# A change to a kernel

A Trainium2 kernel in raw Bass. Each change is traced through the code before it is run; then its result is given, and at the end why.

## The inputs

The reference program's inputs, by name, type and shape:

~~~text
x: float32 [4, 128, 64, 64]
L0_conv_g_w: float32 [64, 128]
L0_conv_g_b: float32 [64]
L0_conv_theta_w: float32 [64, 128]
L0_conv_theta_b: float32 [64]
L0_conv_phi_w: float32 [64, 128]
L0_conv_phi_b: float32 [64]
L0_conv_W_w: float32 [128, 64]
L0_conv_W_b: float32 [128]
L1_conv_Wq: float32 [128, 128]
L1_conv_bq: float32 [128]
L1_conv_Wk: float32 [128, 128]
L1_conv_bk: float32 [128]
L1_conv_Wv: float32 [128, 128]
L1_conv_bv: float32 [128]
~~~

## The kernel

This version passes the check below. Parts that the changes do not touch are left out, as marked.

~~~python
from contextlib import ExitStack
import concourse.bass as bass
from concourse import mybir
ALU = mybir.AluOpType
ACT = mybir.ActivationFunctionType
AX = mybir.AxisListType
F32 = mybir.dt.float32
F32R = mybir.dt.float32r
P = 128
QB = 512
KT = 128
TPG = 2
GC = TPG * QB
SUB = QB // P
P_BUFS = 8
# ... lines 16 to 19 left out
LAG = 3
# ... lines 21 to 39 left out
PHI_AT, G_AT = (11, 9), (13, 12)
OPEN_PHI_AT, OPEN_G_AT = 2, 4
K_AT, V_AT = 11, 11
MOVES_AT = ({6: 0, 8: 1, 10: 2, 12: 3, 14: 4}, {1: 5, 3: 6, 5: 7})
NEXT_Q_AT, NEXT_Q_AT_PAIRS = 14, 15
DIAG_AT = 14
ROW_AT = 15
K_LO_AT = 12
# ... lines 48 to 54 stand in the diff
SENT = tuple(range(4, 16))
ZERO_AT = 14
class Stage:
    def __init__(self, t, layer, b, keys, prev=None, prev_nth=None, prev_b=None, prepares=None, made=None,
                 made_keys=None, prepared_before=None, nxt=None, opening=False, late_values=False):
        self.t, self.layer, self.b, self.keys = t, layer, b, keys
        self.prev, self.prev_nth, self.prev_b = prev, prev_nth, prev_b
        self.prepares, self.made, self.made_keys = prepares, made, made_keys
        self.prepared_before, self.nxt = prepared_before, nxt
        self.opening, self.late_values = opening, late_values
class Step:
    def __init__(self, stage, i, i_known, blocks):
        self.stage, self.layer, self.b, self.i, self.i_known = stage, stage.layer, stage.b, i, i_known
        self.parity = i_known % 2
        self.g = stage.t * blocks + i
        self.nth = self.b * blocks + i
# ... lines 71 to 75 left out
        last = i_known == blocks - 1
# ... lines 77 to 80 left out
        self.ends = self.nxt is None
        self.joins = self.layer == 1 and self.prev == 1 and len(WHOLE[self.b]) == 1
# ... lines 83 to 92 left out
CONST_PARTS = (("wt_theta", P), ("wt_phi", P), ("wt_g", P // 2), ("vec", 8), ("g_bias", 2),
               ("wt_out", P), ("wt_q", P), ("wk", P), ("wt_v", P), ("idt", P))
FIRST_CONSTS = 5
def build(nc, x, consts, out):
    B, C, N = x.shape
    IC = P // 2
    assert C == P and 2 * IC == P and N % (2 * QB) == 0
    BLOCKS = N // QB
    TILES = N // KT
    GROUPS = TILES // TPG
    PIECES = SUB * BLOCKS
    PAIRS = PIECES // 2
    HALF = QB // 2
    assert all(GROUPS == len(a) and sum(a) == PIECES for a in PIECES_AT)
    assert BLOCKS == 8 and LAG == 3 and GROUPS == 2 * P_BUFS
    assert all(sum(len(a) for a in places) == PAIRS for places in (PAIRS_AT, PAIRS_BEHIND_1))
    ADDS = len(ADDED_0)
    assert sorted((SEED_0,) + SENT_0 + ADDED_0) == list(range(GROUPS))
    TPC = QB // KT
    SCALES = (1.0, float(C) ** -0.5)
    X_PARTS = 4
    pieces = [(t, c) for c in range(BLOCKS) for t in range(SUB)]
    pairs = [(t, c) for c in range(BLOCKS // 2) for t in range(SUB)]
    with ExitStack() as ctx:
        def sb(name, shape, dt=F32):
            return ctx.enter_context(nc.sbuf_tensor(name, shape, dt))
        def sem(name):
            return ctx.enter_context(nc.semaphore(name))
        mid = nc.dram_tensor("mid", [B, C, N], F32, kind="Internal").ap()
        scores = ctx.enter_context(nc.psum_tensor("scores", [P, 2, GC], F32))
        rough = ctx.enter_context(nc.psum_tensor("rough", [P, GC], F32))
        acc_out = ctx.enter_context(nc.psum_tensor("acc_out", [P, 2, QB], F32))
        query_max = rough[:, 0:SUB]
# ... lines 126 to 132 left out
        v_vals = sb("v_vals", [P, QB])
        v_hi = sb("v_hi", [P, BLOCKS - 1, QB], F32R)
        v_lo = sb("v_lo", [P, BLOCKS - 1, QB], F32R)
        p_lo = sb("p_lo", [P, len(HI_SLOTS), GC], F32R)
# ... lines 137 to 142 left out
        whole = sb("whole", [P, QB])
        probs_at = nc.sbuf_base
        probs = sb("probs", [P, P_BUFS, GC])
        sb("p_hi_tail", [P, len(HI_SLOTS) - SHARED_BUFS, GC], F32R)
        p_hi = nc.alloc_sbuf_tensor_at("p_hi", [P, len(HI_SLOTS), GC], F32R,
                                       offset=probs_at + (P_BUFS - SHARED_BUFS) * GC * 4)
        diag = sb("diag", [P, 2, QB], F32R)
        piece_max = sb("piece_max", [P, SUB, BLOCKS])
        sums_at = nc.sbuf_base
        sums = sb("sums", [P, GC])
        qry_pad = nc.alloc_sbuf_tensor_at("qry_pad", [P, TPG, QB], F32R, offset=sums_at)
        sent_sums = sb("sent_sums", [P, TPG, GC])
        shift_rows = sb("shift_rows", [P, 2, QB], F32R)
        share = sb("share", [P, KT], F32R)
        total = sb("total", [P, QB])
        o_sb = sb("o_sb", [P, QB])
        rparts = sb("rparts", [P, 2, SUB], F32R)
        rdiag = sb("rdiag", [P, 2, QB], F32R)
        result = sb("result", [P, QB])
        const_sb = sb("const_sb", [P, sum(w for _, w in CONST_PARTS)])
# ... lines 163 to 168 left out
        wt_q, wk, wt_v, idt = part["wt_q"], part["wk"], part["wt_v"], part["idt"]
# ... lines 170 to 174 left out
        def first_image(c):
            return probs[:, 0:4].rearrange("p a (h c) -> p (a h) c", c=QB)[:, c]
# ... lines 177 to 209 left out
        s_whole = sem("s_whole")
        s_plus = sem("s_plus")
        s_copied = sem("s_copied")
        s_sent_0 = sem("s_sent_layer_0")
        s_used = sem("s_used")
        s_y = sem("s_y")
        s_fold = sem("s_fold")
        s_seed = sem("s_seed")
# ... lines 218 to 223 stand in the diff
        s_rdiag = sem("s_rdiag")
        s_rden = sem("s_rden")
        s_wy = sem("s_wy")
        s_norm = sem("s_norm")
        s_done = sem("s_done")
        s_mid = sem("s_mid")
        s_stored = sem("s_stored")
        def cols(t, i, n=QB):
            return t[:, bass.ds(i * n, n)] if not isinstance(i, int) else t[:, i * n:(i + 1) * n]
# ... lines 233 to 236 left out
        def held(c):
            return cols((g_vals, hold)[c // 4], c % 4)
        def rd(ap):
            return ap.bitcast(F32)
# ... lines 241 to 245 left out
        def run_all(eng, block):
# ... lines 247 to 250 left out
            for b in range(B - 2):
# ... lines 252 to 257 left out
            run_stage(eng, Stage(2 * B - 2, 1, B - 2, keys=0, prev=0, prev_nth=(B - 1) * BLOCKS + last, prev_b=B - 1,
                                 prepares="late", made=B - 1, made_keys=1, prepared_before="kv",
                                 nxt=(1, B - 1, 1)), block)
            run_stage(eng, Stage(2 * B - 1, 1, B - 1, keys=1, prev=1, prev_nth=(B - 2) * BLOCKS + last, prev_b=B - 2,
                                 late_values=True), block)
        def slot(st, s):
            return (st.groups_before + s) % SHARP_BUFS if st.layer else SLOTS_0[s % P_BUFS]
        def hi_part(s):
            return p_hi[:, HI_SLOTS[s % len(HI_SLOTS)]]
        def used(g, s):
            return g * GROUPS + s + 1 + P_BUFS
        def added(nth, s):
            return nth * ADDS + max(ADDED_0.index(s), 1) + P_BUFS
        def joined(nth):
            return nth * ADDS + ADDS + P_BUFS
        def sent_0(nth, s):
            return 16 * (nth * len(SENT_0) + SENT_0.index(s) + 1)
# ... lines 275 to 283 left out
        def sent(nth, s):
            return 16 * (nth * len(SENT) // TPG + (s - SENT[0]) // TPG + 1)
        def v_lows(b, c):
            return sum(BLOCKS - split_none(n) for n in range(b)) + c + 1 - (split_none(b) and c > WHOLE_CHUNK)
        def split_none(b):
            return len(WHOLE[b]) == TPG
        def v_parts(b, c):
            if c == WHOLE_CHUNK:
                return v_half[:, 0], v_half[:, 1]
            return v_hi[:, v_chunk(c)], v_lo[:, v_chunk(c)]
        def split_columns(c, src):
            return src[:, 0:HALF] if c == WHOLE_CHUNK else src
        def by_transfer(nth):
            return len(WHOLE[nth // BLOCKS]) == 1 and nth % BLOCKS != BLOCKS - 1
        def joins(nth, kind):
            return sum(by_transfer(n) == kind for n in range(nth + 1))
        def v_chunk(c):
            return c - (c > WHOLE_CHUNK)
        def whole_of(g, s):
            return g * GROUPS + s + 3
        def summed(eng, nth, s):
            if s < 2 * SEEDS:
                eng.wait_ge(s_seed, seeded(nth, s))
            else:
                eng.wait_ge(s_sent[s % TPG], sent(nth, s))
        def probs_free_0(eng, st, s):
# ... lines 310 to 314 left out
                summed_0(eng, st.prev_nth, s + P_BUFS)
            elif st.prev == 1 and s < SHARP_BUFS:
                eng.wait_ge(s_p_lo, halved(st.prev_nth, GROUPS - SHARP_BUFS + s))
                summed(eng, st.prev_nth, GROUPS - SHARP_BUFS + s)
            elif st.prev == 1:
                eng.wait_ge(s_used, used(st.g - 1, s + P_BUFS))
        def probs_free_1(eng, st, s):
            if s >= SHARP_BUFS or st.prev == 1:
# ... lines 323 to 329 stand in the diff
                summed(eng, nth, last)
            else:
                last = P_BUFS + SLOTS_0.index(s)
                eng.wait_ge(s_used, used(st.g - 1, last))
                summed_0(eng, st.prev_nth, last)
        def moved_of(g):
            t, i = divmod(g, BLOCKS)
            if layer_of(t) == 1 or t >= 1 and i == BLOCKS - 1:
                return ()
            return MOVED_FIRST if t >= 2 and i == 0 else MOVED
        def moved_until(g, s):
            return sum(len(moved_of(n)) for n in range(g)) + moved_of(g).index(s) + 1
        def shifted(nth, s):
            return nth * GROUPS + s + 1
        def fold(eng, layer, g, nth):
            if layer == 0:
                eng.wait_ge(s_plus, added(nth, GROUPS - 1))
                eng.wait_ge(s_sent_0, sent_0(nth, SENT_0[-1]))
                eng.tensor_tensor(sums[:], sums[:], sent_sums[:, 0], ALU.add).then_inc(s_plus, 1)
                eng.wait_ge(s_plus, joined(nth))
                halves = sums[:, 0:QB], sums[:, QB:GC]
            else:
                if by_transfer(nth):
                    eng.wait_ge(s_moved_sums, 16 * joins(nth, True))
                else:
                    eng.wait_ge(s_sent[0], sent(nth, GROUPS - 2))
                    eng.wait_ge(s_sent[1], sent(nth, GROUPS - 1))
                    eng.tensor_tensor(sent_sums[:, 0], sent_sums[:, 0], sent_sums[:, 1], ALU.add).then_inc(s_join, 1)
                    eng.wait_ge(s_join, joins(nth, False))
                halves = sent_sums[:, 0, 0:QB], sent_sums[:, 0, QB:GC]
            eng.wait_ge(s_den, g + 1)
            eng.tensor_tensor(total[:], *halves, ALU.add).then_inc(s_fold, 1)
        def add(eng, st, s):
            if s in ADDED_0[1:]:
                eng.wait_ge(s_whole, whole_of(st.g, s))
            if s == ADDED_0[1]:
                if st.prev == 0:
                    eng.wait_ge(s_fold, st.g)
                elif st.prev == 1:
                    eng.wait_ge(s_rough, rough_until(st.g))
                eng.tensor_tensor(sums[:], probs[:, slot(st, ADDED_0[0])], probs[:, slot(st, s)],
                                  ALU.add).then_inc(s_plus, 1)
# ... lines 372 to 380 stand in the diff
            return ((), (), ()) if not st.by_pair else PAIRS_BEHIND_1 if st.prev == 1 else PAIRS_AT
        def pieces_at(st):
            return [0] * GROUPS if not st.by_piece else PIECES_AT[2 if st.padded else st.layer]
        def before(st):
            return st.prev, st.g - 1, st.prev_nth, 1 - st.parity
        def two_banks(m):
            return cols(rough, m % 2)
        rough_pair = rough[:].rearrange("p (h c) -> p h c", c=QB)
        pair_banks = (rough_pair, acc_out[:])
        def half(h):
            return slice(h * IC, (h + 1) * IC)
        def tiles_of_half(src, h):
            return src.rearrange("p (a h k) -> p a h k", h=TPG, k=KT)[:, :, h]
        def layer_of(t):
            return 0 if t < 2 else 1 if t == 2 * B - 1 else 1 - t % 2
        def rough_until(g):
            return sum((PAIRS, PIECES)[layer_of(n // BLOCKS) or padded_queries(n)] for n in range(g + 1))
        def padded_queries(g):
            t, i = divmod(g, BLOCKS)
            return layer_of(t) == 0 and t >= 2 and i == 0
        def pads_until(g):
            return TPG * sum(padded_queries(n) for n in range(g + 1))
        block = ctx.enter_context(nc.Block())
        @block.sync
        def _(sp):
            early = sum(w for _, w in CONST_PARTS[:FIRST_CONSTS])
            sp.dma_start(const_sb[:, 0:early], consts[:, 0:early]).then_inc(s_const, 16)
            for k in range(X_PARTS):
                sp.dma_start(probs[:, k], cols(x[0], k, GC)).then_inc(s_x0[k], 16)
                if k == 1:
                    sp.dma_start(const_sb[:, early:], consts[:, early:]).then_inc(s_late_const, 16)
            def load_q(g, layer, b, i):
# ... lines 413 to 416 left out
                sp.dma_start(x_q[:], cols(image((x, mid)[layer], b), i)).then_inc(s_xq, 16)
            def load_residual(g, layer, b, i):
                sp.wait_ge(s_done, g + 2)
                settle(sp)
                sp.dma_start(x_res[:], cols(image((x, mid)[layer], b), i)).then_inc(s_xres, 16)
            def store_mid(b, i):
                settle(sp)
                sp.dma_start(cols(image(mid, b), i), mid_new[:]).then_inc(s_mid, 16)
            def store_out(b, i):
                settle(sp)
                sp.dma_start(cols(image(out, b), i), result[:]).then_inc(s_stored, 16)
            def load_kv(st, layer, c):
# ... lines 429 to 431 left out
                sp.dma_start(x_kv[:], cols(image((x, mid)[layer], st.stage.made), c)).then_inc(s_xkv, 16)
# ... lines 433 to 457 left out
            def copy_probs(st):
                sp.wait_ge(s_whole, whole_of(st.g, SEED_0))
                if st.prev == 0:
                    sp.wait_ge(s_plus, joined(st.prev_nth))
                elif st.prev == 1:
                    sp.wait_ge(s_fold, st.g)
                settle(sp)
                sp.dma_start(sent_sums[:, 0], probs[:, slot(st, SEED_0)]).then_inc(s_copied, 16)
# ... lines 466 to 483 left out
            sp.wait_ge(s_done, 2 * B * BLOCKS + 2)
            store_out(B - 1, BLOCKS - 1)
            sp.wait_ge(s_stored, 16 * B * BLOCKS + 16)
            sp.wait_ge(s_mid, 16 * B * BLOCKS + 32)
        @block.tensor
        def _(pe):
            mm = nc.tensor.matmul
            def project(place, w, src, done):
                mm(place, w, src, start=True, stop=True).then_inc(done, 1)
            def project_halves(place, src):
                for h in range(TPG):
                    last = mm(place[half(h), 0:HALF].rearrange("p (a k) -> p a k", k=KT), wt_phi[:, half(h)],
                              tiles_of_half(src, h), start=True, stop=True)
                last.then_inc(p_phi, 1)
            def project_keys(place, w, src, done):
                width = w.shape[1]
                for k in range(TPC):
                    last = mm(place[:, k * width:(k + 1) * width], src[:, k * KT:(k + 1) * KT], w,
# ... lines 502 to 506 left out
            def rough_piece(keys, parity, piece, place):
                t, c = piece
                mm(place, qry_a[:, parity, t * P:(t + 1) * P], cols(keys, c), start=True, stop=True).then_inc(s_rough, 1)
            def padded_piece(keys, piece, place):
                t, c = piece
                mm(place, qry_pad[:, c % TPG, t * P:(t + 1) * P], cols(keys, c // TPG), start=True,
                   stop=True).then_inc(s_rough, 1)
            def rough_of_pair(keys, parity, pair, places):
                t, c = pair
                for h in range(TPG):
                    last = mm(places[:, h], qry_a[half(h), parity, t * P:(t + 1) * P], cols(keys, c)[half(h)],
                              start=True, stop=True)
                last.then_inc(s_rough, 1)
            def shift_row(g, parity):
                pe.wait_ge(s_diag, g + 1)
                pe.wait_ge(s_done, g + 1)
                mm(acc_out[:, parity], ones_r[:], diag[:, parity], start=True, stop=True).then_inc(s_row, 1)
            def score_group(st, s, between=None):
                if st.layer == 1 and s >= 2:
                    pe.wait_ge(s_shifted, shifted(st.nth, s - 2))
                elif s < 2 and st.prev == 1:
                    pe.wait_ge(s_shifted, shifted(st.prev_nth, GROUPS + s - 2))
                elif s - 2 in st.moved:
                    pe.wait_ge(s_moved, moved_until(st.g, s - 2))
                elif s < 2 and st.prev == 0 and GROUPS + s - 2 in moved_of(st.g - 1):
                    pe.wait_ge(s_moved, moved_until(st.g - 1, GROUPS + s - 2))
                else:
                    pe.wait_ge(s_whole, whole_of(st.g, s - 2))
# ... lines 535 to 537 left out
                if st.layer == 0:
                    k = slice(s * KT, (s + 1) * KT)
# ... lines 540 to 542 left out
                    for n, (keys, qry) in enumerate(products):
# ... lines 544 to 549 left out
                        for h in range(TPG):
                            last = mm(scores[:, s % 2, h * QB:(h + 1) * QB], keys[half(h)], qry[half(h)],
# ... lines 552 to 556 left out
                for h in range(TPG):
                    k = slice((s * TPG + h) * KT, (s * TPG + h + 1) * KT)
# ... lines 559 to 561 left out
                    mm(place, hi[:, k], qa, start=True, stop=False)
                    mm(place, lo[:, k], qa, start=False, stop=False)
                    if s == 0 and h == 0:
                        pe.wait_ge(l_q, g + 1)
                    last = mm(place, hi[:, k], qb, start=False, stop=True)
                last.then_inc(s_scores, 1)
            def halved_values(b, first_block, g, nth, parity, s):
                if s == 0:
                    pe.wait_ge(s_done, g + 1)
                    pe.wait_ge(s_row_sb, g + 1)
                if first_block:
                    pe.wait_ge(l_v, v_lows(b, s // TPG))
                pe.wait_ge(s_p_lo, halved(nth, s))
                for h in range(TPG):
                    k = slice((s % TPG * TPG + h) * KT, (s % TPG * TPG + h + 1) * KT)
                    hi, lo = (part[:, k] for part in v_parts(b, s // TPG))
                    at = slice(h * QB, (h + 1) * QB)
                    tile = s * TPG + h
                    mm(acc_out[:, parity], hi, hi_part(s)[:, at], start=tile == 0, stop=False)
                    mm(acc_out[:, parity], hi, p_lo[:, s % len(HI_SLOTS), at], start=False, stop=False)
                    last = mm(acc_out[:, parity], lo, hi_part(s)[:, at], start=False, stop=tile == TILES - 1)
                last.then_inc(s_used, 1)
            def value_batch(vals, g, parity, first):
                if first == 0:
                    pe.wait_ge(s_done, g + 1)
                    pe.wait_ge(s_row_sb, g + 1)
                for s in range(first, first + BATCH):
                    pe.wait_ge(s_whole, whole_of(g, s))
                    for h in range(TPG):
                        p = probs[:, SLOTS_0[s % P_BUFS], h * QB:(h + 1) * QB]
                        last = mm(acc_out[h * IC:(h + 1) * IC, parity], cols(vals, s * TPG + h, IC), p,
                                  start=s == 0, stop=s == GROUPS - 1)
# ... lines 594 to 603 stand in the diff
                    halved_values(st.prev_b, False, st.g - 1, st.prev_nth, 1 - st.parity, GROUPS + s - LAG)
# ... lines 605 to 611 stand in the diff
                elif s >= LAG and st.layer == 1:
                    halved_values(st.b, st.opens, st.g, st.nth, st.parity, s - LAG)
                if s > BATCH and s % BATCH == BATCH_AT and st.layer == 0:
                    value_batch(g_first if st.stage.opening else g_vals, st.g, st.parity, s - BATCH - BATCH_AT)
            def denominators(g, parity):
                pe.wait_ge(s_y, g + 1)
                pe.wait_ge(s_fold, g + 1)
                for t in range(SUB):
# ... lines 620 to 627 stand in the diff
                pe.wait_ge(s_norm, g + 1)
                mm(acc_out[:, parity], wt_out, o_sb[:], start=True, stop=True).then_inc(s_wy, 1)
            def small_products():
                pe.wait_ge(s_late_const, 16)
                mm(rough[:, QB:QB + 2], wk, ones[:, 0:2], start=True, stop=True)
                mm(rough[:, QB + 2:QB + 4], wt_out, g_bias, start=True, stop=True).then_inc(s_small, 1)
            def busy(n):
                for _ in range(n):
                    mm(scores[:, 0, 0:QB], ones[:], total[:], start=True, stop=True)
# ... lines 637 to 642 left out
            def first_g(c):
                if c >= 2:
                    pe.wait_ge(h_g, c - 1)
                project_keys(scores[:, c % 2, QB:GC], wt_phi_g, first_image(c), p_g)
# ... lines 647 to 681 left out
            def block_program(st):
                at = pieces_at(st)
                mid, before_values, behind_values = pairs_at(st)
                free_bank = acc_out[:, 1 - st.parity]
                stage = st.stage
                m = 0
                def piece():
# ... lines 689 to 694 left out
                    if m == 0 and st.padded:
                        pe.wait_ge(s_zero, pads_until(st.g + 1) // TPG)
                        pe.wait_ge(h_pad, pads_until(st.g + 1))
                    if t == 0 and st.padded:
                        pe.wait_ge(h_phi, st.nxt_b * BLOCKS + c // TPG * TPG + 2)
# ... lines 700 to 727 left out
                for s in range(GROUPS):
# ... lines 729 to 744 left out
                    def row():
                        if stage.prepares == "kv":
                            pe.wait_ge(h_v, stage.made * BLOCKS + st.i + 1)
                            if st.i != WHOLE_CHUNK or not split_none(stage.made):
# ... lines 749 to 769 left out
                    if s == rden_at(st) and st.prev is not None:
                        reciprocal_rows(st.g - 1, 1 - st.parity)
# ... lines 772 to 784 left out
                    if s == V_AT and stage.prepares in ("kv", "late"):
                        pe.wait_ge(s_xkv, 16 * st.g + 16)
                        pe.wait_ge(s_done, st.g + 2)
                        project_keys(free_bank, wt_v, x_kv[:], p_v)
                    if s in behind_values:
                        pair()
                    if s == NEXT_Q_AT and st.next_q and not st.by_pair:
                        pe.wait_ge(s_reduced, rough_until(st.g + 1) + 1)
# ... lines 793 to 801 stand in the diff
            def copy(dst, src, bias=None, scale=1.0):
                if bias is None:
                    return nc.scalar.activation(dst, src, ACT.Copy)
                return nc.scalar.activation(dst, src, ACT.Identity, bias=bias, scale=scale)
            def scaled(dst, src, scale):
                return nc.scalar.activation(dst, src, ACT.Copy, scale=scale)
            def take_q_hi(g, layer, parity, src):
                act.wait_ge(p_q, g + 1)
                copy(qry_a[:, parity], src, (TH_B, Q_B)[layer]).then_inc(h_q, 1)
            def pad_q(g, parity):
                act.wait_ge(s_zero, pads_until(g) // TPG)
                act.wait_ge(h_q, g + 1)
                for h in range(TPG):
                    copy(qry_pad[half(h), h], rd(qry_a[half(h), parity])).then_inc(h_pad, 1)
            def take_phi(n, keys, c, src, buf):
                act.wait_ge(p_phi, n + 1)
                copy(buf[:, 0:HALF], src[:, 0:HALF], PHI_B)
                copy(cols(keys_a[keys], c, HALF), src[:, 0:HALF], PHI_B).then_inc(h_phi, 1)
            def take_g(n, vals, c, src):
                act.wait_ge(p_g, n + 1)
                copy(cols(vals, c, TPC * IC), src[:, 0:TPC * IC]).then_inc(h_g, 1)
            def make_k(n, keys, c, src):
                act.wait_ge(l_k, n + 1)
                copy(cols(keys_a[keys], c), src, K_B, K_S).then_inc(s_k_hi, 1)
                copy(whole[:], src, K_B, K_S).then_inc(h_k, 1)
            def take_v(n, c, src):
                act.wait_ge(p_v, n + 1)
                if c == WHOLE_CHUNK and not split_none(n // BLOCKS):
                    copy(v_vals[:, HALF:QB], src[:, HALF:QB])
                    copy(v_half[:, 0], src[:, 0:HALF]).then_inc(h_v, 1)
                else:
                    copy(v_vals[:] if c == WHOLE_CHUNK else v_hi[:, v_chunk(c)], src).then_inc(h_v, 1)
            def hold_v(n, c, src):
                act.wait_ge(p_v, n + 1)
                copy(held(c), src).then_inc(h_hold, 1)
            def move_v(g, c):
                act.wait_ge(s_used, used(g, TPG * c + 1))
                act.wait_ge(h_hold, c + 1)
                copy(v_vals[:] if c == WHOLE_CHUNK else v_hi[:, v_chunk(c)], held(c)).then_inc(h_v, 1)
            def shift_to_row(g, parity):
                act.wait_ge(s_row, g + 1)
                copy(shift_rows[:, parity], acc_out[:, parity]).then_inc(s_row_sb, 1)
            def reciprocal_diag(g, part):
                act.wait_ge(s_rparts, 2 * g + part + 1)
                for t in range(SUB):
                    last = scaled(rdiag[:, part, t * P:(t + 1) * P], idt, rd(rparts[:, part, t:t + 1]))
                last.then_inc(s_rdiag, 1)
            def take_output(g, parity):
                act.wait_ge(s_used, (g + 1) * GROUPS + P_BUFS)
                act.wait_ge(s_done, g + 2)
                copy(o_sb[:], acc_out[:, parity]).then_inc(s_y, 1)
# ... lines 853 to 859 stand in the diff
                        act.wait_ge(s_plus, added(st.prev_nth, GROUPS - SHARED_BUFS + HI_SLOTS[s % ahead]))
                    nc.scalar.activation(hi_part(s), place, ACT.Exp, scale=SCALES[1])
                nc.scalar.activation(place, place, ACT.Exp, scale=SCALES[1]).then_inc(s_whole, 1)
            def probs_moved(st, s):
                act.wait_ge(s_moved, moved_until(st.g, s))
                place = probs[:, slot(st, s)]
                nc.scalar.activation(place, place, ACT.Exp, scale=SCALES[0]).then_inc(s_whole, 1)
            def probs_direct(st, s):
                act.wait_ge(s_scores, st.g * GROUPS + s + 1)
                probs_free_0(act, st, s)
                nc.scalar.activation(probs[:, slot(st, s)], scores[:, s % 2], ACT.Exp,
                                     scale=SCALES[0]).then_inc(s_whole, 1)
# ... lines 872 to 875 left out
            for kind, n in (("phi", 0), ("phi", 1)) + BEHIND_FIRST:
                if kind == "phi":
                    if n >= 2:
                        act.wait_ge(l_phi, n)
                    take_phi(n, 0, n, scores[:, n % 2, 0:QB], (whole, x_kv)[n % 2])
                elif kind == "g":
                    act.wait_ge(p_g, n + 1)
                    copy(cols(g_first, n, TPC * IC).rearrange("p (a k) -> p a k", k=IC),
                         scores[:, n % 2, QB:GC].rearrange("p (a k) -> p a k", k=P)[:, :, IC:P]).then_inc(h_g, 1)
# ... lines 885 to 887 left out
            def block_program(st):
                free_bank = acc_out[:, 1 - st.parity]
                stage = st.stage
                def prepare_phi(c, s, phi_at, g_at):
                    n = stage.made * BLOCKS + c
                    if s == phi_at + 1:
# ... lines 894 to 896 left out
                        take_phi(n, stage.made_keys, c, free_bank, whole)
# ... lines 898 to 905 left out
                for s in range(GROUPS):
# ... lines 907 to 911 left out
                    if s in st.moved and (s < GROUPS - 2 or not st.by_pair):
# ... lines 913 to 915 left out
                    if s == GROUPS - 1 and st.next_q:
                        act.wait_ge(s_scores, (st.g + 1) * GROUPS)
# ... lines 918 to 920 left out
                    if st.by_pair and s == GROUPS - 1:
# ... lines 922 to 926 left out
                    if s in (DEN_AT + 1, DEN_AT + 2) and st.prev is not None:
                        reciprocal_diag(st.g - 1, s - DEN_AT - 1)
# ... lines 929 to 934 left out
                    if s == V_AT + 1 and stage.prepares == "kv":
                        take_v(stage.made * BLOCKS + st.i, st.i, free_bank)
                    if s == V_AT + 1 and stage.prepares == "late":
                        hold_v(stage.made * BLOCKS + st.i, st.i, free_bank)
                    if stage.prepares == "late" and st.new_keys and s in MOVES_AT[0]:
                        move_v(st.g, MOVES_AT[0][s])
                    if stage.late_values and st.opens and s in MOVES_AT[1]:
                        move_v(st.g - 1, MOVES_AT[1][s])
# ... lines 943 to 949 stand in the diff
            def reduce_piece(n, piece, src):
                t, c = piece
                dve.wait_ge(s_rough, n + 1)
                nc.vector.reduce_max(piece_max[:, t, c:c + 1], src, AX.X).then_inc(s_reduced, 1)
            def reduce_pair(n, pair, src):
                t, c = pair
                dve.wait_ge(s_rough, n + 1)
                nc.vector.reduce_max(piece_max[:, t, TPG * c:TPG * (c + 1)], src, AX.X).then_inc(s_reduced, 1)
            def split_q(g, layer, parity, src):
                dve.wait_ge(h_q, g + 1)
                nc.vector.scalar_tensor_tensor(out=qry_b[:, parity], in0=src, scalar=(TH_B, Q_B)[layer],
                                               in1=rd(qry_a[:, parity]), op0=ALU.add,
                                               op1=ALU.subtract).then_inc(l_q, 1)
            def shift(g, parity):
# ... lines 964 to 966 left out
                nc.vector.tensor_tensor(
                    diag[:, parity].rearrange("p (t c) -> p t c", c=P),
                    neg_ident[:].unsqueeze(1).to_broadcast([P, SUB, P]),
                    query_max.unsqueeze(2).to_broadcast([P, SUB, P]), ALU.mult).then_inc(s_diag, 1)
            def shift_scores(st, s):
                dve.wait_ge(s_scores, st.g * GROUPS + s + 1)
                probs_free_1(dve, st, s)
                dve.wait_ge(s_row_sb, st.g + 1)
                nc.vector.tensor_tensor(
                    probs[:, slot(st, s)].rearrange("p (h c) -> p h c", c=QB),
                    scores[:, s % 2].rearrange("p (h c) -> p h c", c=QB),
                    rd(shift_rows[:, st.parity]).unsqueeze(1).to_broadcast([P, TPG, QB]), ALU.add).then_inc(s_shifted, 1)
            def move_scores(st, s):
                dve.wait_ge(s_scores, st.g * GROUPS + s + 1)
                probs_free_0(dve, st, s)
                dve.wait_ge(s_row_sb, st.g + 1)
                nc.vector.tensor_tensor(
                    probs[:, slot(st, s)].rearrange("p (h c) -> p h c", c=QB),
                    scores[:, s % 2].rearrange("p (h c) -> p h c", c=QB),
                    rd(shift_rows[:, st.parity]).unsqueeze(1).to_broadcast([P, TPG, QB]), ALU.add).then_inc(s_moved, 1)
            def split_v(n, c, src):
                dve.wait_ge(h_v, n + 1)
                hi, lo = v_parts(n // BLOCKS, c)
                nc.vector.tensor_tensor(lo, split_columns(c, src), rd(hi), ALU.subtract).then_inc(l_v, 1)
            def reciprocals(g, parity):
                dve.wait_ge(s_den, g + 2)
                den = acc_out[:, parity, 0:2 * SUB].rearrange("p (t c) -> p t c", c=2)[:, :, 0:1]
                rcol = acc_out[:, parity, 2 * SUB:3 * SUB]
                nc.vector.reciprocal(rcol.unsqueeze(2), den).then_inc(s_rcol, 1)
                dve.wait_ge(s_rcol, g + 1)
                nc.vector.tensor_copy(rparts[:, 0], rcol).then_inc(s_rparts, 1)
                dve.wait_ge(s_rparts, 2 * g + 1)
                nc.vector.tensor_tensor(rparts[:, 1], rcol, rd(rparts[:, 0]), ALU.subtract).then_inc(s_rparts, 1)
            def normalise(layer, g, nth, parity):
                dve.wait_ge(s_rden, g + 1)
                if layer == 0:
                    nc.vector.tensor_tensor(o_sb[:], o_sb[:], acc_out[:, parity], ALU.mult).then_inc(s_norm, 1)
# ... lines 1004 to 1009 stand in the diff
                    dve.wait_ge(s_wy, nth + 1)
                    dve.wait_ge(s_mid, 16 * nth + 32)
                    src, dst, bias = acc_out[:, parity], mid_new[:], OUT_B
                else:
                    dve.wait_ge(s_norm, g + 1)
                    dve.wait_ge(s_stored, 16 * nth + 16)
                    src, dst, bias = acc_out[:, parity], result[:], V_B
                nc.vector.scalar_tensor_tensor(out=dst, in0=src, scalar=bias, in1=x_res[:],
                                               op0=ALU.add, op1=ALU.add).then_inc(s_done, 1)
            for free, n in ((s_reduced, 1), (s_whole, 2), (s_plus, P_BUFS),
                            (s_den, 1), (s_used, P_BUFS), (s_done, 2), (s_stored, 16),
# ... lines 1021 to 1023 left out
            nc.vector.memset(total[:], 1.0).then_inc(s_fill, 1)
# ... lines 1025 to 1028 left out
            for m, pair in enumerate(pairs):
                reduce_pair(m, pair, pair_banks[m % 2])
                if m == 0:
                    dve.wait_ge(s_late_const, 16)
                    nc.vector.tensor_scalar(neg_ident[:], idt, -1.0, None, ALU.mult).then_inc(s_neg, 1)
# ... lines 1034 to 1037 left out
            nc.vector.tensor_tensor(OUT_B, rough[:, QB + 2:QB + 3], vec[:, 7:8], ALU.add).then_inc(s_vec, 1)
            dve.wait_ge(s_vec, 2)
            split_q(1, 0, 1, rough[:, 0:QB])
            def block_program(st):
# ... lines 1042 to 1049 left out
                for s in range(GROUPS):
# ... lines 1051 to 1058 left out
                        finish(*before(st))
                    if s == DIAG_AT and st.nxt is not None:
                        shift(st.g + 1, 1 - st.parity)
                    if st.layer == 1 and at[s] == 3:
                        reduce_piece(rough_until(st.g) + m, pieces[m], two_banks(m))
                        m += 1
                    behind_pair = s > 0 and s in before_values
                    if s in st.moved and not behind_pair:
# ... lines 1067 to 1072 stand in the diff
                    if st.layer == 0 and at[s] == 3:
                        reduce_piece(rough_until(st.g) + m, pieces[m], two_banks(m))
                        m += 1
                    reduce(before_values, s)
                    if s in st.moved and behind_pair:
                        move_scores(st, s)
                    if s == V_LO_AT and st.stage.prepares == "kv" and (st.i != WHOLE_CHUNK or not split_none(st.stage.made)):
                        split_v(st.stage.made * BLOCKS + st.i, st.i, acc_out[:, 1 - st.parity])
                    reduce(behind_values, s)
# ... lines 1082 to 1089 stand in the diff
        @block.gpsimd
        def _(pool):
            def lo_part(dst, w, hi, done):
                nc.gpsimd.tensor_tensor(dst, w, rd(hi), ALU.subtract).then_inc(done, 1)
            def split_phi(n, keys, c, buf):
                pool.wait_ge(h_phi, n + 1)
                lo_part(cols(keys_b[keys], c, HALF), buf[:, 0:HALF], cols(keys_a[keys], c, HALF), l_phi)
            def split_k(n, keys, c):
                pool.wait_ge(h_k, n + 1)
                lo_part(cols(keys_b[keys], c), whole[:], cols(keys_a[keys], c), l_k)
            def split_held(n, c):
                pool.wait_ge(h_v, n + 1)
                lo_part(v_lo[:, v_chunk(c)], held(c), v_hi[:, v_chunk(c)], l_v)
            def split_probs(st, s):
                pool.wait_ge(s_whole, whole_of(st.g, s))
                lo_part(p_lo[:, s % len(HI_SLOTS)], probs[:, slot(st, s)], hi_part(s), s_p_lo)
            def seed(st, s):
                pool.wait_ge(s_whole, whole_of(st.g, s + 1))
                if st.prev is not None:
                    pool.wait_ge(s_fold, st.g)
                nc.gpsimd.tensor_tensor(sent_sums[:, s // 2], probs[:, slot(st, s)], probs[:, slot(st, s + 1)],
                                        ALU.add).then_inc(s_seed, 1)
            def send_0(st, s):
                pool.wait_ge(s_whole, whole_of(st.g, s))
                if s == SENT_0[0]:
                    pool.wait_ge(s_copied, 16 * st.nth + 16)
                else:
                    pool.wait_ge(s_sent_0, sent_0(st.nth, SENT_0[SENT_0.index(s) - 1]))
                settle(pool)
                nc.gpsimd.dma_start(sent_sums[:, 0], probs[:, slot(st, s)], accum_op=ALU.add).then_inc(s_sent_0, 16)
            def join(nth):
                pool.wait_ge(s_sent[0], sent(nth, GROUPS - 2))
# ... lines 1122 to 1127 stand in the diff
                    pool.wait_ge(s_seed, seeded(st.nth, 2 * (s - SENT[0])))
                else:
                    pool.wait_ge(s_sent[s % TPG], sent(st.nth, s - TPG))
                settle(pool)
                nc.gpsimd.dma_start(sent_sums[:, s % TPG], probs[:, slot(st, s)],
                                    accum_op=ALU.add).then_inc(s_sent[s % TPG], 16)
            nc.gpsimd.memset(share[:].bitcast(F32), 1.0 / IC).then_inc(s_ones, 1)
            for c in range(BLOCKS):
                split_phi(c, 0, c, (whole, x_kv)[c % 2])
            def zero_pads(st):
                pool.wait_ge(s_fold, st.g)
                nc.gpsimd.memset(qry_pad[:].bitcast(F32), 0.0).then_inc(s_zero, 1)
            def block_program(st):
                stage = st.stage
                for s in range(GROUPS):
# ... lines 1143 to 1145 left out
                        c = MOVES_AT[1][s - 1]
                        split_held(st.b * BLOCKS + c, c)
                    if st.joins and s == JOIN_AT:
                        join(st.prev_nth)
                    if s == (FOLD_JOINED_AT if st.joins else FOLD_AT[st.prev][st.layer]):
                        layer, g, nth, _ = before(st)
                        fold(pool, layer, g, nth)
                    if st.layer == 0 and s in SENT_0:
# ... lines 1154 to 1165 stand in the diff
                        c = st.i + 1 if stage.opening else st.i
                        split_phi(stage.made * BLOCKS + c, stage.made_keys, c, whole)
                    if s == K_LO_AT and stage.prepares in ("kv", "late"):
                        split_k(stage.made * BLOCKS + st.i, stage.made_keys, st.i)
                    if stage.prepares == "late" and st.new_keys and s - 1 in MOVES_AT[0]:
                        c = MOVES_AT[0][s - 1]
                        if c != WHOLE_CHUNK:
                            split_held(stage.made * BLOCKS + c, c)
            run_all(pool, block_program)
def kernel(x, L0_conv_g_w, L0_conv_g_b, L0_conv_theta_w, L0_conv_theta_b, L0_conv_phi_w, L0_conv_phi_b,
# ... lines 1176 to 1194 left out
    parts = {
# ... lines 1196 to 1198 left out
        "idt": np.eye(P, dtype=np.float32), "vec": vec, "g_bias": g_bias,
# ... lines 1200 to 1211 left out
~~~

## The check

Each version is built for the chip and then run in the instruction-level simulator with its race detector on. The run must end, and the outputs must be finite and agree with the reference within bounds. A version can fail by a data race, a semaphore race, a deadlock, NaN or inf, wrong values, a read of memory that it has not written, or a refusal by the build. The simulator fills memory that was never written with NaN and refuses most reads of bytes that still belong to an earlier tile. The race detector takes semaphore waits and drains, with what follows from them, as order. Queue order serves between TensorE's matmuls and transposes, except in the row-tile case below; on another engine it does not order a compute instruction's write after an earlier compute instruction's read, whatever the distance. It also counts as data races, when nothing orders them, two engines on one PSUM bank and 32-partition quadrant, reads included; two matmuls from different row tiles of one tiling mode into one bank and quadrant; and two Pool instructions in which different Q7 cores both read or both write the same 16 partitions, the cores being counted from each operand's start partition. A wait on an engine's compute instruction covers its earlier compute instructions. Most reads of SBUF or PSUM bytes last written under another tensor's name are refused, padding included.

## Change 1, to the kernel above

~~~diff
--- before.py
+++ after.py
@@ -48,7 +48,8 @@
 V_LO_AT = 13
 WHOLE_CHUNK = 1
 WHOLE = ((3,), (3,), (2, 3), (2, 3))
-HALVED = tuple(tuple(s for s in range(16) if s not in whole) for whole in WHOLE)
+WHOLE_END = (2, 3, 8, 13, 14, 15)
+ADDED_END = (12, 13, 14, 15)
 SEEDS = 2
 SEED_AT = ({2: 0, 3: 2}, {3: 0, 4: 2})
 JOIN_AT, FOLD_JOINED_AT = 2, 3
@@ -218,6 +219,9 @@
         s_sent = [sem(f"s_sent_{n}") for n in range(TPG)]
         s_join = sem("s_join")
         s_moved_sums = sem("s_moved_sums")
+        s_end_join = sem("s_end_join")
+        s_end_sum = sem("s_end_sum")
+        s_end_diag = sem("s_end_diag")
         s_den = sem("s_den")
         s_rcol = sem("s_rcol")
         s_rparts = sem("s_rparts")
@@ -323,7 +327,7 @@
                 nth, g, last = st.nth, st.g, s - SHARP_BUFS
                 if last < 0:
                     nth, g, last = st.prev_nth, st.g - 1, last + GROUPS
-                if last in WHOLE[nth // BLOCKS]:
+                if last in wholes(nth):
                     eng.wait_ge(s_used, used(g, last))
                 else:
                     eng.wait_ge(s_p_lo, halved(nth, last))
@@ -372,9 +376,12 @@
             elif s in ADDED_0[2:]:
                 eng.wait_ge(s_plus, added(st.nth, ADDED_0[ADDED_0.index(s) - 1]))
                 eng.tensor_tensor(sums[:], sums[:], probs[:, slot(st, s)], ALU.add).then_inc(s_plus, 1)
+        def wholes(nth):
+            return WHOLE_END if nth == B * BLOCKS - 1 else WHOLE[nth // BLOCKS]
+        def halves(nth):
+            return tuple(s for s in range(GROUPS) if s not in wholes(nth))
         def halved(nth, s):
-            b, i = divmod(nth, BLOCKS)
-            return BLOCKS * sum(len(a) for a in HALVED[:b]) + i * len(HALVED[b]) + HALVED[b].index(s) + 1
+            return sum(len(halves(n)) for n in range(nth)) + halves(nth).index(s) + 1
         def rden_at(st):
             return RDEN_AT_PAIRS if st.by_pair and st.prev == 0 else RDEN_AT
         def pairs_at(st):
@@ -594,10 +601,11 @@
                     last.then_inc(s_used, 1)
             def value_group(st, s):
                 pe.wait_ge(s_whole, whole_of(st.g, s))
+                vals = v_vals if s // TPG == WHOLE_CHUNK else held(s // TPG)
                 for h in range(TPG):
                     p = probs[:, slot(st, s), h * QB:(h + 1) * QB]
-                    last = mm(acc_out[:, st.parity], cols(v_vals, s % TPG * TPG + h, KT), p,
-                              start=False, stop=False)
+                    last = mm(acc_out[:, st.parity], cols(vals, s % TPG * TPG + h, KT), p,
+                              start=False, stop=s * TPG + h == TILES - 1)
                 last.then_inc(s_used, 1)
             def values(st, s):
                 if s < LAG and st.prev == 1:
@@ -605,7 +613,7 @@
                 if s == BATCH_AT and st.prev == 0:
                     first = st.stage.opening or (st.opens and st.layer == 0)
                     value_batch(g_first if first else g_vals, st.g - 1, 1 - st.parity, GROUPS - BATCH)
-                if s >= LAG and st.layer == 1 and s - LAG in WHOLE[st.b]:
+                if s >= LAG and st.layer == 1 and s - LAG in wholes(st.nth):
                     if st.opens:
                         pe.wait_ge(h_v, st.b * BLOCKS + WHOLE_CHUNK + 1)
                     value_group(st, s - LAG)
@@ -620,8 +628,10 @@
                     last = mm(acc_out[:, parity, 2 * t:2 * t + 2], total[:, t * P:(t + 1) * P], ones[:, 0:2],
                               start=True, stop=True)
                 last.then_inc(s_den, 1)
-            def reciprocal_rows(g, parity):
-                pe.wait_ge(s_rdiag, 2 * g + 2)
+            def reciprocal_rows(g, parity, ends=False):
+                pe.wait_ge(s_rdiag, 2 * g + (1 if ends else 2))
+                if ends:
+                    pe.wait_ge(s_end_diag, 1)
                 mm(acc_out[:, parity], ones_r[:], rdiag[:, 0], start=True, stop=False)
                 mm(acc_out[:, parity], ones_r[:], rdiag[:, 1], start=False, stop=True).then_inc(s_rden, 1)
             def out_projection(g, parity):
@@ -793,9 +803,12 @@
                         next_queries(st.g + 2, st.next_q[0], two_banks(1))
                 if st.ends:
                     for s in range(GROUPS - LAG, GROUPS):
-                        halved_values(st.b, False, st.g, st.nth, st.parity, s)
+                        if s in wholes(st.nth):
+                            value_group(st, s)
+                        else:
+                            halved_values(st.b, False, st.g, st.nth, st.parity, s)
                     denominators(st.g, st.parity)
-                    reciprocal_rows(st.g, st.parity)
+                    reciprocal_rows(st.g, st.parity, ends=True)
             run_all(pe, block_program)
         @block.scalar
         def _(act):
@@ -853,7 +866,7 @@
             def probs_shifted(st, s):
                 act.wait_ge(s_shifted, shifted(st.nth, s))
                 place = probs[:, slot(st, s)]
-                if s in HALVED[st.b]:
+                if s in halves(st.nth):
                     ahead = len(HI_SLOTS)
                     act.wait_ge(s_used, used(st.g, s - ahead) if s >= ahead else used(st.g - 1, s + GROUPS - ahead))
                     if st.prev == 0 and HI_SLOTS[s % ahead] < SHARED_BUFS and s < P_BUFS:
@@ -943,7 +956,6 @@
                 if st.ends:
                     take_output(st.g, st.parity)
                     reciprocal_diag(st.g, 0)
-                    reciprocal_diag(st.g, 1)
             run_all(act, block_program)
         @block.vector
         def _(dve):
@@ -1004,6 +1016,26 @@
                 else:
                     nc.vector.tensor_tensor(acc_out[:, parity], o_sb[:], acc_out[:, parity],
                                             ALU.mult).then_inc(s_norm, 1)
+            def add_end(st, n, onto, s):
+                dve.wait_ge(s_whole, whole_of(st.g, s))
+                if n:
+                    dve.wait_ge(s_end_sum, n)
+                nc.vector.tensor_tensor(sums[:], onto, probs[:, slot(st, s)], ALU.add).then_inc(s_end_sum, 1)
+            def fold_end(st):
+                add_end(st, 1, sums[:], ADDED_END[2])
+                dve.wait_ge(s_end_join, 1)
+                dve.wait_ge(s_end_sum, 2)
+                nc.vector.tensor_tensor(sums[:], sums[:], sent_sums[:, 0], ALU.add).then_inc(s_end_sum, 1)
+                add_end(st, 3, sums[:], ADDED_END[3])
+                dve.wait_ge(s_end_sum, 4)
+                dve.wait_ge(s_den, st.g + 1)
+                nc.vector.tensor_tensor(total[:], sums[:, 0:QB], sums[:, QB:GC], ALU.add).then_inc(s_fold, 1)
+            def diag_end(g):
+                dve.wait_ge(s_rparts, 2 * g + 2)
+                for t in range(SUB):
+                    last = nc.vector.tensor_scalar(rdiag[:, 1, t * P:(t + 1) * P], idt, rd(rparts[:, 1, t:t + 1]), None,
+                                                   ALU.mult)
+                last.then_inc(s_end_diag, 1)
             def finish(layer, g, nth, parity):
                 dve.wait_ge(s_xres, 16 * g + 16)
                 if layer == 0:
@@ -1067,6 +1099,8 @@
                         move_scores(st, s)
                     if st.layer == 1:
                         shift_scores(st, s)
+                    if st.ends and s == GROUPS - 2:
+                        add_end(st, 0, probs[:, slot(st, ADDED_END[0])], ADDED_END[1])
                     for _ in range(min(at[s], 2)):
                         reduce_piece(rough_until(st.g) + m, pieces[m], two_banks(m))
                         m += 1
@@ -1082,8 +1116,9 @@
                 if st.next_q:
                     split_q(st.g + 2, st.next_q[0], st.parity, two_banks(1))
                 if st.ends:
-                    fold(dve, st.layer, st.g, st.nth)
+                    fold_end(st)
                     reciprocals(st.g, st.parity)
+                    diag_end(st.g)
                     normalise(st.layer, st.g, st.nth, st.parity)
                     finish(st.layer, st.g, st.nth, st.parity)
             run_all(dve, block_program)
@@ -1122,6 +1157,11 @@
                 pool.wait_ge(s_sent[1], sent(nth, GROUPS - 1))
                 settle(pool)
                 nc.gpsimd.dma_start(sent_sums[:, 0], sent_sums[:, 1], accum_op=ALU.add).then_inc(s_moved_sums, 16)
+            def join_end(st):
+                last = SENT[-1] - len(ADDED_END)
+                pool.wait_ge(s_sent[0], sent(st.nth, last - 1))
+                pool.wait_ge(s_sent[1], sent(st.nth, last))
+                nc.gpsimd.tensor_tensor(sent_sums[:, 0], sent_sums[:, 0], sent_sums[:, 1], ALU.add).then_inc(s_end_join, 1)
             def send(st, s):
                 pool.wait_ge(s_whole, whole_of(st.g, s))
                 if s - TPG not in SENT:
@@ -1154,12 +1194,14 @@
                         send_0(st, s)
                     elif st.layer == 0:
                         add(pool, st, s)
-                    if st.layer == 1 and s in HALVED[st.b]:
+                    if st.layer == 1 and s in halves(st.nth):
                         split_probs(st, s)
-                    if st.layer == 1 and s in SENT:
+                    if st.layer == 1 and s in SENT and not (st.ends and s in ADDED_END):
                         send(st, s)
                     if st.layer == 1 and s in SEED_AT[st.joins]:
                         seed(st, SEED_AT[st.joins][s])
+                    if st.ends and s == GROUPS - 1:
+                        join_end(st)
                     if stage.opening and st.opens and s == OPEN_PHI_AT + 1:
                         split_phi(BLOCKS, stage.made_keys, 0, whole)
                     if s == PHI_AT[st.prev or 0] + 1 and stage.prepares == "phi" and not (stage.opening and st.new_keys):
~~~

### Trace

1. Hunks in order.
- Constants: `HALVED` goes; `WHOLE_END = (2, 3, 8, 13, 14, 15)` and `ADDED_END = (12, 13, 14, 15)` come.
- Semaphores `s_end_join`, `s_end_sum`, `s_end_diag`.
- `probs_free_1` tests `wholes(nth)`; new `wholes` and `halves`; `halved` counts by summing.
- PE: `value_group` picks `v_vals` or `held(c)` and gains a stop flag; `values` tests `wholes(st.nth)`.
- PE: `reciprocal_rows(..., ends)` changes its waits; the ending loop may call `value_group`.
- ACT: `probs_shifted` tests `halves`; the final `reciprocal_diag(st.g, 1)` is removed.
- DVE: `add_end`, `fold_end`, `diag_end`, writing `sums`, `total`, `rdiag[:, 1]`.
- Pool: `join_end`; sends 12 to 15 of the last block dropped.

2. Which block changes? `WHOLE` has four entries, so B=4. The ending step is t=7, i=7: nth=31, g=63, b=3. `wholes(31)` is `WHOLE_END`; every other nth keeps `WHOLE[b]`. `halves(31)` = 0,1,4,5,6,7,9,10,11,12, ten groups. For nth<31 the sum in `halved` equals the old formula. At nth=31, s=12 is the tenth increment, and Pool runs `split_probs` on exactly those ten, ascending. The counts agree.

3. Does the name `halves` collide? `fold` assigns a local `halves` in both branches before `*halves`, so the function in `build` is hidden only there. `probs_shifted` and Pool's block see the function.

4. PE values. At iteration 11, s-LAG=8 takes `value_group(8)`; iteration 15 takes `halved_values` for 12; the ending loop takes 13, 14, 15 as whole. Start comes from group 0's tile 0 in `halved_values`; stop from `s * TPG + h == TILES - 1`, 15*2+1=31. For groups 2 and 3, chunk 1 still selects `v_vals`. Each call increments `s_used` once, so `used(63, s)` = 1008+s+9 holds, and `take_output` waits 64*16+8=1032, the value after group 15.

5. Are the held chunks there? Groups 8, 13, 14/15 use chunks 4, 6, 7: columns 0, 2, 3 of `hold`. They are written by `hold_v` in stage 6. Is that write ordered before the PE read? In block 0 of stage 7 PE waits `l_v` for each chunk; Pool's `split_held` came after `h_v`, and `move_v` is on ACT after `hold_v` with its wait on `h_hold`. So the chain holds. Chunks 5 to 7 are still read from `held` during stage 7's first block, and stage 7 prepares nothing, so no printed line overwrites them later. The declaration of `hold` is left out. Bias and content match: `move_v` copies `held(c)` into `v_hi`, with `v_lo` as remainder, so the whole value is the same sum.

6. Probability buffers. Group 8 skips `hi_part` and `p_lo`. Its slot's next writer, group 8+SHARP_BUFS if that exists, waits `used(g, 8)` and `summed`, which covers PE and the DMA send. PE issues group 8 at iteration 11, right by the scores of 11, so for a shift at 12 or later there is no cycle. Could `summed` ask for groups 12 to 15 of the last block, which are never sent? Only if SHARP_BUFS were 3 or less; its value is left out, while the largest asked group is 15-SHARP_BUFS. A reused high-part slot waits `used(st.g, s - ahead)`, and since `s_used` rises in order, a whole group in between only makes that wait stronger.

7. The denominator. Groups 0 to 3 are seeds, 4 to 11 sends, 12 to 15 DVE adds: all sixteen once. `join_end`: last=15-4=11, so it waits `s_sent[0]` for `sent(31, 10)` = 16*(186+4) and `s_sent[1]` for `sent(31, 11)`, the same number. Four sends per semaphore are issued in this block (4,6,8,10 and 5,7,9,11), so both values are reached, and they are full counts. Pool adds F32 SBUF to SBUF, which is legal; both operands start at partition 0, so each Q7 core keeps its own partitions.

8. DVE adds by hand. After `shift_scores(14)`, `add_end(0)` waits `s_whole` for 13, whose shift was issued on the trip before; `s_end_sum`=1. Then 14 waits 1 and gives 2; the joined sums wait `s_end_join` 1 and `s_end_sum` 2, giving 3; 15 waits 3, giving 4; `total` waits 4. The Trainium skill warns that the drain does not make a same-engine read after write safe on VectorE, so these waits are needed, and each dependent step has one.

9. Is the first write to `sums` free? It shares bytes with `qry_pad`. Its last use is the layer-0 stage t=5, folded in stage 6 with `s_fold`; PE's `denominators` waits `s_fold` and DVE has since waited `s_den` many times. The first write covers all of `sums` under that name, so no read meets `qry_pad` bytes. `total` waits `s_den` ≥ 64, which is `denominators(62)` done with reading it.

10. Can `add_end(0)` stall the machine? ACT needs `s_shifted` of 13 and, since 13 is whole, no `s_used` wait. PE's scores of 15 need only `s_shifted` of 13. Group 15's shift comes at DVE's next trip, before `fold_end`. Pool's `join_end` depends on DMAs and not on `fold_end`. Some ACT lines inside the loop are left out, but the printed ones show no dependence on later DVE work.

11. Reciprocals. The removed ACT call took with it a wait on `s_rparts` 128 and one `s_rdiag` increment. ACT's part 0 brings `s_rdiag` to 127; PE waits 2*63+1=127 and `s_end_diag` 1. Does PE still wait for DVE's last PSUM read of `rcol`? `diag_end` waits `s_rparts` 2g+2=128, which is that subtraction, before incrementing, so the bank is free of DVE when PE writes it. `diag_end` itself touches only SBUF. Its write of `rdiag[:, 1]` follows PE's earlier read because `normalise` for 62 waited `s_rden`. The increment on the fourth `tensor_scalar` covers the first three; the per-partition scalar is F32 [P, 1], and the output is declared F32R as the matmul wants.

12. Other removed waits: the final `fold` also incremented `s_join`, and nth=31 is its last use, so no one waits for the missing count. `s_fold` still reaches 64, which `denominators(63)` needs. All DMAs issued in the last block are waited for.

13. Weighing. The riskiest new access is PE reading `held(4)`, `held(6)` and `held(7)` in the last block, closed by `pe.wait_ge(l_v, v_lows(b, s // TPG))` in stage 7's first block. The second is the bank reuse in `reciprocal_rows`, closed by `pe.wait_ge(s_end_diag, 1)`. No fault follows from the printed lines; what remains is the unseen layout of `hold` and SHARP_BUFS. The forecast is a pass.

Verdict before the run: it passes the check (chance of passing: 82 in 100).

### Result

The version passed the check. It also gave the right result on a Trainium2 chip.

## Why change 1 passed

A near version failed with a data race:

~~~text
PsumBankConflict: PSUM bank conflict (core 0): PE WRITE(acc_out) and the earlier DVE READ(acc_out) both use PSUM bank 7, partitions 0-31, and nothing orders them: the earlier instruction is DVE instruction #2850 and engine PE is only synchronized with DVE instructions through #2849.
Prior Instruction I-32509 : DVE TensorTensor wait:S[s_rparts]>=127 out=[dt.float32r@rparts_set+4:[[8, 128], [1, 4]]] in=[dt.float32@acc_out_set+520:[[1024, 128], [1, 4]], dt.float32@rparts_set:[[8, 128], [1, 4]]] op=AluOpType.subtract  update:S[s_rparts]++1
[cut]
~~~

From that version to this one:

~~~diff
--- before.py
+++ after.py
@@ -631,7 +631,7 @@
             def reciprocal_rows(g, parity, ends=False):
                 pe.wait_ge(s_rdiag, 2 * g + (1 if ends else 2))
-                mm(acc_out[:, parity], ones_r[:], rdiag[:, 0], start=True, stop=False)
                 if ends:
                     pe.wait_ge(s_end_diag, 1)
+                mm(acc_out[:, parity], ones_r[:], rdiag[:, 0], start=True, stop=False)
                 mm(acc_out[:, parity], ones_r[:], rdiag[:, 1], start=False, stop=True).then_inc(s_rden, 1)
             def out_projection(g, parity):
~~~

The place most easily broken is the last block's bank `acc_out[:, 1]`. DVE still reads the reciprocals there while PE is about to write the reciprocal rows over them.

In the earlier kernel PE waited for `s_rdiag` at 2g+2 = 128. ACT's part 1 came after its wait for `s_rparts` 128, so that covered DVE's subtraction. The change removes that ACT call. The remaining ACT part waits only for `s_rparts` 127, the `tensor_copy`, so `s_rdiag` 127 says nothing about the subtraction.

The line that now covers it is `pe.wait_ge(s_end_diag, 1)`. `diag_end` first waits for `s_rparts` 2g+2 = 128 and only then increments `s_end_diag`.

The near version put the first `mm` of `reciprocal_rows` above that wait. Its message names DVE instruction #2850, the subtract waiting on `s_rparts>=127` and reading `acc_out_set+520`, which is parity 1, column 8, where `rcol` starts. PE was synchronized only through #2849.

The message's rule, that two engines may not use one PSUM bank unordered, reads included, matches the Trainium skill's PSUM page, which counts by bank and 32-partition quadrant and describes a collision error on the chip. The near version on a chip is not run.

The trace in hindsight. The forecast was right. Step 11 decided it: it asked whether PE still waits for DVE's last PSUM read and closed that with `s_end_diag`, after `s_rparts` 128. Step 5 has one false phrase, "PE waits `l_v` for each chunk": groups 2 and 3 of image 3 are whole, so chunk 1 waits for `h_v`. Groups 13 to 15 of that block are issued in the next block with `first_block` False, so chunk 7 has no `l_v` wait either, and only six of the eight chunks have one. Of the chunks read from `held`, 4 and 6 have it. Chunk 7 is covered by PE's wait for `s_p_lo` on groups 14 and 15, which Pool's `split_probs` raises after its `split_held` of chunk 7, so the conclusion stands. Step 13 names the `l_v` wait for `held(7)` too, and is false there for the same reason. Steps 5 and 6 rested on the left-out layout of `hold` and value of `SHARP_BUFS`; the pass shows that neither broke this run. Step 13 put the `held` reads above the bank reuse, which the near version shows to be the closer risk.

To carry over. When a change drops one of two producers that an engine waited for before overwriting a PSUM bank, check that the replacement wait still follows the other engine's last read of that bank and stands above the first matmul that writes it, not only above the matmul that needs the new data.
